# A change to a kernel

A Trainium2 kernel in Tile for eight cores. Each change is traced through the code before it is run; then its result is given, and at the end why.

## The inputs

From the reference program:

~~~python
kernel_name = 'mk_sandwich_d2_jaxref_r8_917bb6'
~~~

The reference program's inputs, by name, type and shape, before any split over the cores:

~~~text
L0_attn_x: bfloat16 [2, 1024, 256]
L0_attn_wq_codes: bfloat16 [256, 2048]
L0_attn_wq_scales: bfloat16 [8, 2048]
L0_attn_bq: bfloat16 [2048]
L0_attn_wk_codes: bfloat16 [256, 2048]
L0_attn_wk_scales: bfloat16 [8, 2048]
L0_attn_bk: bfloat16 [2048]
L0_attn_wv_codes: bfloat16 [256, 2048]
L0_attn_wv_scales: bfloat16 [8, 2048]
L0_attn_bv: bfloat16 [2048]
L0_attn_wo_codes: bfloat16 [2048, 256]
L0_attn_wo_scales: bfloat16 [64, 256]
L0_attn_bo: bfloat16 [256]
L0_ffn_gate_w: bfloat16 [704, 256]
L0_ffn_up_w: bfloat16 [704, 256]
L0_ffn_down_w: bfloat16 [256, 704]
L0_ffn_gate_s: bfloat16 [704]
L0_ffn_up_s: bfloat16 [704]
L0_ffn_down_s: bfloat16 [256]
L1_attn_w_attn: bfloat16 [256, 768]
L1_attn_b_attn: bfloat16 [768]
L1_attn_w_proj: bfloat16 [256, 256]
L1_attn_b_proj: bfloat16 [256]
L1_ffn_gate_w: bfloat16 [16, 256]
L1_ffn_Wg: bfloat16 [16, 256, 128]
L1_ffn_Wu: bfloat16 [16, 256, 128]
L1_ffn_Wd: bfloat16 [16, 128, 256]
L1_ffn_sWg: bfloat16 [256, 256]
L1_ffn_sWu: bfloat16 [256, 256]
L1_ffn_sWd: bfloat16 [256, 256]
~~~

## The kernel

This version passes the check below. Lines that stand in the diff are not repeated here, as marked.

~~~python
import math
from concourse import mybir
import concourse.bass as bass
AF = mybir.ActivationFunctionType
OP = mybir.AluOpType
BF = mybir.dt.bfloat16
F32 = mybir.dt.float32
I32 = mybir.dt.int32
ALL = ("core_a", "core_b", "hbm")
G8 = [list(range(8))]
EPS = 1e-5
def input_shard_spec():
    return {
        "L0_attn_wq_codes": (None, ALL), "L0_attn_wq_scales": (None, ALL), "L0_attn_bq": (ALL,),
        "L0_attn_wk_codes": (None, ALL), "L0_attn_wk_scales": (None, ALL), "L0_attn_bk": (ALL,),
        "L0_attn_wv_codes": (None, ALL), "L0_attn_wv_scales": (None, ALL), "L0_attn_bv": (ALL,),
    }
def kernel(tc, ins, outs):
    nc = tc.nc
    V, S, T, P, SY = nc.vector, nc.scalar, nc.tensor, nc.gpsimd, nc.sync
    x = ins["L0_attn_x"]
    out = outs[0]
    with tc.sbuf_pool(name="cst", bufs=1) as cst, tc.sbuf_pool(name="wk", bufs=2) as wk, \
            tc.sbuf_pool(name="sm", bufs=2) as sm, tc.psum_pool(name="ps", bufs=2) as ps:
        def psS(dt=F32, w=1024):
            return ps.tile([128, w], dt, name="psS", tag="S", bufs=2)
        def psA(shape, dt=F32):
            return ps.tile(shape, dt, name="psA", tag="A", bufs=2)
        def psM(shape, dt=F32):
            return ps.tile(shape, dt, name="psM", tag="M", bufs=2)
        identb = cst.tile([128, 128], BF, name="identb")
        identf = cst.tile([128, 128], F32, name="identf")
        maskb = cst.tile([128, 128], BF, name="maskb")
        onesr = cst.tile([1, 128], BF, name="onesr")
        nhalf = cst.tile([128, 8], F32, name="nhalf")
        P.memset(nhalf[:], -0.5)
        P.memset(identb[:], 0.0)
        P.affine_select(out=identb[:], in_=identb[:], compare_op=OP.not_equal, fill=1.0, base=0,
                        pattern=[[-1, 128]], channel_multiplier=1)
        V.tensor_copy(identf[:], identb[:])
        P.memset(onesr[:], 1.0)
        P.memset(maskb[:], 0.0)
# ... lines 43 to 67 stand in the diff
        gw = ins["L0_ffn_gate_w"]
        SY.dma_start_transpose(out=gT[:], in_=gw[:, :])
        SY.dma_start_transpose(out=uT[:], in_=ins["L0_ffn_up_w"][:, :])
        dw = ins["L0_ffn_down_w"]
        SY.dma_start_transpose(out=dT[:, 0:5, :], in_=dw[:, 0:640])
        SY.dma_start_transpose(out=dT[:, 5, :], in_=dw[:, 576:704])
        rgT = cst.tile([128, 2, 16], BF, name="rgT")
        SY.dma_start_transpose(out=rgT[:], in_=ins["L1_ffn_gate_w"][:, :])
        gsb = cst.tile([128, 704], BF, name="gsb")
        usb = cst.tile([128, 704], BF, name="usb")
        dsb = cst.tile([128, 256], BF, name="dsb")
        SY.dma_start(out=gsb[:], in_=ins["L0_ffn_gate_s"][:].partition_broadcast(128))
# ... lines 80 to 86 stand in the diff
                         in_=ins["L0_attn_wo_scales"][:, :].rearrange("(n r) f -> r n f", r=4)[r, :, :].unsqueeze(0).to_broadcast([32, 16, 256]))
        bor = cst.tile([1, 256], BF, name="bor")
        SY.dma_start(out=bor[:], in_=ins["L0_attn_bo"][:].unsqueeze(0))
        pid = SY.partition_id()
        xo = [cst.tile([128, 256], BF, name=f"xo{b}") for b in range(2)]
        for b in range(2):
            SY.dma_start(out=xo[b][:], in_=x[b, bass.ds(pid * 128, 128), :])
        wa = cst.tile([128, 2, 3, 32], BF, name="wa")
        wav = ins["L1_attn_w_attn"][:, :].rearrange("(n p) (t f) -> p n t f", p=128, t=3)
        for t in range(3):
            SY.dma_start(out=wa[:, :, t, :], in_=wav[:, :, t, bass.ds(pid * 32, 32)])
        bav = ins["L1_attn_b_attn"][:].rearrange("(t f) -> t f", t=3)
        ba = cst.tile([64, 2], BF, name="ba")
        P.memset(ba[:], 0.0)
        for t in range(2):
            for h in range(2):
                SY.dma_start(out=ba[32 * h:32 * h + 16, t:t + 1], in_=bav[t, bass.ds(pid * 32 + 16 * h, 16)].unsqueeze(1))
        bvl = cst.tile([128, 32], BF, name="bvl")
        SY.dma_start(out=bvl[:], in_=bav[2, bass.ds(pid * 32, 32)].partition_broadcast(128))
        wp = cst.tile([128, 2, 256], BF, name="wp")
        SY.dma_start(out=wp[:], in_=ins["L1_attn_w_proj"][:, :].rearrange("(n p) f -> p n f", p=128))
        bpr = cst.tile([1, 256], BF, name="bpr")
        SY.dma_start(out=bpr[:], in_=ins["L1_attn_b_proj"][:].unsqueeze(0))
        Wg = cst.tile([128, 18, 2, 128], BF, name="Wg")
        Wu = cst.tile([128, 18, 2, 128], BF, name="Wu")
        Wd = cst.tile([128, 18, 256], BF, name="Wd")
        for e0 in range(0, 16, 4):
            for (W, nm) in ((Wg, "Wg"), (Wu, "Wu")):
                for c in range(2):
                    SY.dma_start(out=W[:, e0:e0 + 4, c, :],
                                 in_=ins[f"L1_ffn_{nm}"][e0:e0 + 4, c * 128:c * 128 + 128, :].rearrange("e p i -> p e i"))
        for (W, nm) in ((Wg, "sWg"), (Wu, "sWu")):
            for c in range(2):
                SY.dma_start(out=W[:, 16:18, c, :],
# ... lines 121 to 146 stand in the diff
            ve = sm.tile([128, n], F32, name="ve", tag=f"ve{n}")
            V.tensor_scalar(ve[:], mv[:, :, 1], EPS, None, OP.add)
            rs = sm.tile([128, n], F32, name="rs", tag=f"rs{n}")
            P.tensor_tensor(rs[:], ve[:], nhalf[:, 0:n], OP.pow)
            return rs
        def ln_stats(src):
            st = sm.tile([128, 6], F32, name="st")
            V.bn_stats(st[:], src)
            mv = sm.tile([128, 1, 2], F32, name="mv")
            V.bn_aggr(mv[:, 0, :], st[:])
            return mv, rstd_of(mv, 1)
        def ln_apply(dst, src, mv, rs):
            V.tensor_scalar(dst, src, mv[:, 0, 0:1], rs[:, 0:1], OP.subtract, OP.mult)
        def a2a(dst, src, pat, stream, kind):
            with tc.collective(replica_groups=G8, shared_outs=[dst], sems=1, stream=stream) as cc:
# ... lines 162 to 264 stand in the diff
                pu = psM([128, 3, 128])
                for (pp, W) in ((pg, gT), (pu, uT)):
                    for i in range(3):
                        it = g3 * 3 + i
                        i0 = it * 128 if it < 5 else 576
                        for c in range(2):
                            T.matmul(pp[:, i, :], W[:, c, i0:i0 + 128], hT[:, c, :], start=c == 0, stop=c == 1)
                th = sm.tile([128, 3, 128], BF, name="th")
                S.activation(out=th[:], in_=pg[:], func=AF.Tanh, scale=0.5)
# ... lines 274 to 360 stand in the diff
            for c in range(2):
                T.transpose(pt[:, c, :], yv[:, c * 128:c * 128 + 128], identb[:])
            yT = sm.tile([128, 2, 128], BF, name="yT")
            V.tensor_copy(yT[:], pt[:])
            pa = psA([128, 256])
# ... lines 366 to 379 stand in the diff
            hT = sm.tile([128, 2, 128], BF, name="hTm")
# ... lines 381 to 386 stand in the diff
            sg = sm.tile([128, 16], F32, name="sg")
            S.activation(out=sg[:], in_=pr[:], func=AF.Tanh, scale=0.5)
            V.tensor_scalar(sg[:], sg[:], 1.0, 0.5, OP.add, OP.mult)
            m8 = sm.tile([128, 8], F32, name="m8")
            V.max(m8[:], sg[:])
            rp = sm.tile([128, 16], F32, name="rp")
            V.match_replace(rp[:], m8[:], sg[:], 0.0)
            ck = sm.tile([128, 16], F32, name="ck")
            V.tensor_tensor(ck[:], sg[:], rp[:], OP.subtract)
            den = sm.tile([128, 1], F32, name="den")
            V.tensor_reduce(den[:], m8[:], mybir.AxisListType.X, OP.add)
            V.tensor_scalar(den[:], den[:], 1e-6, None, OP.add)
            rd = sm.tile([128, 1], F32, name="rd")
            V.reciprocal(rd[:], den[:])
            cb = sm.tile([128, 16], F32, name="cb")
            V.tensor_scalar(cb[:], ck[:], rd[:, 0:1], 1.25, OP.mult, OP.mult)
            cB = sm.tile([128, 18, 128], BF, name="cB", bufs=1)
            V.memset(cB[:, 16:18, :], 0.5)
            pt = psM([16, 128])
            T.transpose(pt[:], cb[:], identf[:])
            cT = sm.tile([16, 128], BF, name="cT")
            V.tensor_copy(cT[:], pt[:])
            for e4 in range(4):
                pc = psM([128, 4, 128])
# ... lines 411 to 416 stand in the diff
                gu = psS()
                pg = gu[:, 0:n * 128].rearrange("p (e t) -> p e t", e=n)
                pu = gu[:, 512:512 + n * 128].rearrange("p (e t) -> p e t", e=n)
                for (pp, W) in ((pg, Wg), (pu, Wu)):
                    for i in range(n):
                        for c in range(2):
                            T.matmul(pp[:, i, :], W[:, e0 + i, c, :], hT[:, c, :], start=c == 0, stop=c == 1)
                th = sm.tile([128, 4, 128], BF, name="thm")
                S.activation(out=th[:, 0:n, :], in_=pg, func=AF.Tanh, scale=0.5)
                a = sm.tile([128, 4, 128], BF, name="am")
                V.scalar_tensor_tensor(a[:, 0:n, :], th[:, 0:n, :], 1.0, pg, OP.add, OP.mult)
# ... lines 428 to 433 stand in the diff
                T.matmul(pa[:], hh[:, e, :], Wd[:, e, :], start=j == 0, stop=j == 17)
            mv, rs = ln_stats(pa[:])
            t = sm.tile([128, 256], F32, name="t")
# ... lines 437 to 452 stand in the diff
~~~

## The check

Each version is built for the chip and then run in the instruction-level simulator with its race detector on. The run must end, and the outputs must be finite and agree with the reference within bounds. A version can fail by a data race, a semaphore race, a deadlock, NaN or inf, wrong values, a read of memory that it has not written, or a refusal by the build. The simulator fills memory that was never written with NaN and refuses most reads of bytes that still belong to an earlier tile. Tile gives a tile its slot at its first write; tiles of one tag take their slots in the order in which the code first writes them, while other ready work may be reordered; a deadlock over slots is found when the kernel is built.

## Change 1, to the kernel above

~~~diff
--- before.py
+++ after.py
@@ -43,25 +43,35 @@
         P.affine_select(out=maskb[:], in_=maskb[:], compare_op=OP.is_ge, fill=-1e30, base=0,
                         pattern=[[1, 128]], channel_multiplier=-1)
         xb = [cst.tile([128, 8, 256], BF, name=f"xb{b}") for b in range(2)]
-        for hf in range(2):
-            SY.dma_start(out=xb[0][:, hf * 4:hf * 4 + 4, :],
-                         in_=x[0, hf * 512:hf * 512 + 512, :].rearrange("(n p) c -> p n c", p=128))
+        for c4 in range(4):
+            SY.dma_start(out=xb[0][:, c4 * 2:c4 * 2 + 2, :],
+                         in_=x[0, c4 * 256:c4 * 256 + 256, :].rearrange("(n p) c -> p n c", p=128))
         wc, scl = {}, {}
-        for m in ("k", "q", "v"):
+        def load_w(m, e):
             wc[m] = cst.tile([128, 2, 256], BF, name=f"wc{m}")
             scl[m] = cst.tile([128, 2, 256], BF, name=f"scl{m}")
-            S.dma_start(out=wc[m][:], in_=ins[f"L0_attn_w{m}_codes"][:, :].rearrange("(n p) f -> p n f", p=128))
-            for c in range(2):
-                SY.dma_start(out=scl[m][:, c, :],
-                             in_=ins[f"L0_attn_w{m}_scales"][4 * c:4 * c + 4, :].unsqueeze(1).to_broadcast([4, 32, 256]))
+            e.dma_start(out=wc[m][:], in_=ins[f"L0_attn_w{m}_codes"][:, :].rearrange("(n p) f -> p n f", p=128))
+            for c in range(2):
+                e.dma_start(out=scl[m][:, c, :],
+                            in_=ins[f"L0_attn_w{m}_scales"][4 * c:4 * c + 4, :].unsqueeze(1).to_broadcast([4, 32, 256]))
+        load_w("k", S)
+        load_w("q", S)
         bqk = cst.tile([128, 2, 2], BF, name="bqk")
         SY.dma_start(out=bqk[:, 0, :], in_=ins["L0_attn_bq"][:].rearrange("(h d) -> d h", d=128))
         SY.dma_start(out=bqk[:, 1, :], in_=ins["L0_attn_bk"][:].rearrange("(h d) -> d h", d=128))
+        load_w("v", SY)
         bvb = cst.tile([128, 256], BF, name="bvb")
         SY.dma_start(out=bvb[:], in_=ins["L0_attn_bv"][:].partition_broadcast(128))
-        SY.dma_start(out=xb[1][:], in_=x[1, :, :].rearrange("(n p) c -> p n c", p=128))
+        for c4 in range(2):
+            SY.dma_start(out=xb[1][:, c4 * 4:c4 * 4 + 4, :],
+                         in_=x[1, c4 * 512:c4 * 512 + 512, :].rearrange("(n p) c -> p n c", p=128))
         bqkf = cst.tile([128, 2, 2], F32, name="bqkf")
-        V.tensor_copy(bqkf[:], bqk[:])
+        P.tensor_copy(bqkf[:], bqk[:])
+        warm = psM([128, 512])
+        wsrc = cst.tile([128, 512], BF, name="wsrc")
+        P.memset(wsrc[:], 0.0)
+        for _ in range(12):
+            T.matmul(warm[:], identb[:], wsrc[:], start=True, stop=True)
         gT = cst.tile([128, 2, 704], BF, name="gT")
         uT = cst.tile([128, 2, 704], BF, name="uT")
         dT = cst.tile([128, 6, 256], BF, name="dT")
@@ -80,7 +90,7 @@
         SY.dma_start(out=usb[:], in_=ins["L0_ffn_up_s"][:].partition_broadcast(128))
         SY.dma_start(out=dsb[:], in_=ins["L0_ffn_down_s"][:].partition_broadcast(128))
         woc = cst.tile([128, 16, 256], BF, name="woc")
-        wos = wk.tile([128, 16, 256], BF, name="wos", tag="Pt", bufs=4)
+        wos = wk.tile([128, 16, 256], BF, name="wos", tag="Pt", bufs=5)
         SY.dma_start(out=woc[:], in_=ins["L0_attn_wo_codes"][:, :].rearrange("(n p) f -> p n f", p=128))
         for r in range(4):
             SY.dma_start(out=wos[32 * r:32 * r + 32, :, :],
@@ -121,26 +131,29 @@
                              in_=ins[f"L1_ffn_{nm}"][c * 128:c * 128 + 128, :].rearrange("p (e i) -> p e i", e=2))
         SY.dma_start(out=Wd[:, 0:16, :], in_=ins["L1_ffn_Wd"][:, :, :].rearrange("e p f -> p e f"))
         SY.dma_start(out=Wd[:, 16:18, :], in_=ins["L1_ffn_sWd"][:, :].rearrange("(e p) f -> p e f", p=128))
-        w = {}
+        w = wc
         for m in ("k", "q", "v"):
-            w[m] = wc[m]
             V.tensor_tensor(w[m][:], wc[m][:], scl[m][:], OP.mult)
         wo = woc
-        P.tensor_tensor(wo[:], woc[:], wos[:], OP.mult)
-        for c in range(2):
-            P.tensor_tensor(gT[:, c, :], gT[:, c, :], gsb[:], OP.mult)
-            P.tensor_tensor(uT[:, c, :], uT[:, c, :], usb[:], OP.mult)
-        P.tensor_scalar(dsb[:], dsb[:], 0.5, None, OP.mult)
-        for i in range(6):
-            P.tensor_tensor(dT[:, i, :], dT[:, i, :], dsb[:], OP.mult)
         waq = cst.tile([128, 2, 2, 64], BF, name="waq")
-        P.memset(waq[:], 0.0)
-        for h in range(2):
-            P.tensor_copy(waq[:, :, :, 32 * h:32 * h + 16], wa[:, :, 0:2, 16 * h:16 * h + 16])
         baf = cst.tile([64, 2], F32, name="baf")
-        P.tensor_copy(baf[:], ba[:])
         rgTf = cst.tile([128, 2, 16], F32, name="rgTf")
-        P.tensor_copy(rgTf[:], rgT[:])
+        def prep_late():
+            for i in range(16):
+                P.tensor_tensor(wo[:, i, :], woc[:, i, :], wos[:, i, :], OP.mult)
+            for c in range(2):
+                for h in range(2):
+                    f = slice(352 * h, 352 * h + 352)
+                    P.tensor_tensor(gT[:, c, f], gT[:, c, f], gsb[:, f], OP.mult)
+                    P.tensor_tensor(uT[:, c, f], uT[:, c, f], usb[:, f], OP.mult)
+            P.tensor_scalar(dsb[:], dsb[:], 0.5, None, OP.mult)
+            for i in range(6):
+                P.tensor_tensor(dT[:, i, :], dT[:, i, :], dsb[:], OP.mult)
+            P.memset(waq[:], 0.0)
+            for h in range(2):
+                P.tensor_copy(waq[:, :, :, 32 * h:32 * h + 16], wa[:, :, 0:2, 16 * h:16 * h + 16])
+            P.tensor_copy(baf[:], ba[:])
+            P.tensor_copy(rgTf[:], rgT[:])
         rl0 = cst.tile([128, 2, 2, 8], F32, name="rl0")
         rl1 = cst.tile([128, 2, 8, 2], F32, name="rl1")
         def rstd_of(mv, n):
@@ -162,103 +175,136 @@
                 (recv,) = cc.sems
                 inc = cc.remote_dma_broadcast_einops(dst, src, remote_sem=recv, **{kind: pat})
                 cc.wait_inc(recv, inc, acquire=[dst])
-        qT, kT, vA = {}, {}, {}
-        def l0_qkv(b):
+        qT, kT, vA, xTs = {}, {}, {}, {}
+        def l0_ln(b):
             early = b == 0
             xn = xb[b]
             st = sm.tile([128, 8, 6], F32, name="st8", bufs=2)
             mv = sm.tile([128, 8, 2], F32, name="mv8", bufs=2)
+            nm = sm.tile([128, 8], F32, name="nm8", bufs=2)
+            xT = wk.tile([128, 2, 1024], BF, name="xT")
+            xTs[b] = xT
             for hf in range(2):
                 for i in range(hf * 4, hf * 4 + 4):
                     V.bn_stats(st[:, i, :], xb[b][:, i, :])
                     V.bn_aggr(mv[:, i, :], st[:, i, :])
                 rs = rstd_of(mv[:, hf * 4:hf * 4 + 4, :], 4)
+                if early:
+                    V.scalar_tensor_tensor(nm[:, hf * 4:hf * 4 + 4], mv[:, hf * 4:hf * 4 + 4, 0], -1.0, rs[:], OP.mult, OP.mult)
                 for i in range(4):
                     ii = hf * 4 + i
-                    V.tensor_scalar(xn[:, ii, :], xb[b][:, ii, :], mv[:, ii, 0:1], rs[:, i:i + 1], OP.subtract, OP.mult)
-            xT = wk.tile([128, 2, 1024], BF, name="xT")
-            for hf in range(2):
+                    if early and i % 2 == 0:
+                        S.activation(out=xn[:, ii, :], in_=xb[b][:, ii, :], func=AF.Identity,
+                                     scale=rs[:, i:i + 1], bias=nm[:, ii:ii + 1])
+                    else:
+                        V.tensor_scalar(xn[:, ii, :], xb[b][:, ii, :], mv[:, ii, 0:1], rs[:, i:i + 1], OP.subtract, OP.mult)
+                yield 0
                 pt = psM([128, 2, 512], BF)
                 for i in range(4):
                     for c in range(2):
                         T.transpose(pt[:, c, i * 128:i * 128 + 128], xn[:, hf * 4 + i, c * 128:c * 128 + 128], identb[:])
                 if early:
-                    S.copy(xT[:, :, hf * 512:hf * 512 + 512], pt[:])
+                    S.copy(xT[:, 0, hf * 512:hf * 512 + 512], pt[:, 0, :])
+                    V.tensor_copy(xT[:, 1, hf * 512:hf * 512 + 512], pt[:, 1, :])
                 else:
                     V.tensor_copy(xT[:, :, hf * 512:hf * 512 + 512], pt[:])
+                yield 460
             qT[b] = wk.tile([128, 2, 1024], BF, name="qT")
             kT[b] = wk.tile([128, 2, 1024], BF, name="kT")
             vA[b] = wk.tile([128, 8, 2, 130], BF, name="vA")
             P.memset(vA[b][:, :, :, 128:129], 1.0)
-            for h in range(2):
-                for (dst, m, j) in ((kT[b], "k", 1), (qT[b], "q", 0)):
-                    for hf in range(2):
-                        pm = psM([128, 512])
-                        for c in range(2):
-                            T.matmul(pm[:], w[m][:, c, h * 128:h * 128 + 128], xT[:, c, hf * 512:hf * 512 + 512],
-                                     start=c == 0, stop=c == 1)
-                        if early and m == "q":
-                            S.activation(out=dst[:, h, hf * 512:hf * 512 + 512], in_=pm[:], func=AF.Identity,
-                                         bias=bqkf[:, j, h:h + 1])
-                        else:
-                            V.tensor_scalar(dst[:, h, hf * 512:hf * 512 + 512], pm[:], bqkf[:, j, h:h + 1], None, OP.add)
+        def l0_qk(b, h, todo, act=()):
+            for (m, hf) in todo:
+                dst, j = (kT[b], 1) if m == "k" else (qT[b], 0)
+                pm = psM([128, 512])
+                for c in range(2):
+                    T.matmul(pm[:], w[m][:, c, h * 128:h * 128 + 128], xTs[b][:, c, hf * 512:hf * 512 + 512],
+                             start=c == 0, stop=c == 1)
+                if (m, hf) in act:
+                    S.activation(out=dst[:, h, hf * 512:hf * 512 + 512], in_=pm[:], func=AF.Identity,
+                                 bias=bqkf[:, j, h:h + 1])
+                else:
+                    V.tensor_scalar(dst[:, h, hf * 512:hf * 512 + 512], pm[:], bqkf[:, j, h:h + 1], None, OP.add)
+                yield 430
+        def l0_v(b):
             for i2 in range(4):
                 pm = psM([128, 2, 256])
                 for i in range(2):
                     for c in range(2):
-                        T.matmul(pm[:, i, :], xT[:, c, (i2 * 2 + i) * 128:(i2 * 2 + i) * 128 + 128], w["v"][:, c, :],
+                        T.matmul(pm[:, i, :], xTs[b][:, c, (i2 * 2 + i) * 128:(i2 * 2 + i) * 128 + 128], w["v"][:, c, :],
                                  start=c == 0, stop=c == 1)
                 for i in range(2):
                     V.tensor_tensor(vA[b][:, i2 * 2 + i, :, 0:128], pm[:, i, :].rearrange("p (h d) -> p h d", h=2),
                                     bvb[:].rearrange("p (h d) -> p h d", h=2), OP.add)
-        OT, OR = {}, {}
-        def l0_attn(b):
-            sc = 1.0 / math.sqrt(128.0)
-            OT[b] = wk.tile([128, 8, 2, 128], BF, name="OT", bufs=1)
-            for h in range(2):
-                Pt = [wk.tile([128, 4, 1024], BF, name="Pt", bufs=4) for _ in range(2)]
-                for kt in range(8):
-                    s = psS()
-                    for j in range(2):
-                        T.matmul(s[:, j * 512:j * 512 + 512], kT[b][:, h, kt * 128:kt * 128 + 128],
-                                 qT[b][:, h, j * 512:j * 512 + 512], start=True, stop=True)
-                    S.activation(out=Pt[kt // 4][:, kt % 4, :], in_=s[:], func=AF.Exp, scale=sc)
-                for (q0, n) in ((0, 3), (3, 3), (6, 2)):
-                    pa = psA([128, 3, 130])
-                    for i in range(n):
-                        for kt in range(8):
-                            T.matmul(pa[:, i, 0:129], Pt[kt // 4][:, kt % 4, (q0 + i) * 128:(q0 + i) * 128 + 128], vA[b][:, kt, h, 0:129],
-                                     start=kt == 0, stop=kt == 7)
-                    V.reciprocal(rl0[:, b, h, q0:q0 + n], pa[:, 0:n, 128])
-                    on = sm.tile([128, 3, 128], BF, name="on")
-                    V.tensor_tensor(on[:, 0:n, :], pa[:, 0:n, 0:128],
-                                    rl0[:, b, h, q0:q0 + n].unsqueeze(2).to_broadcast([128, n, 128]), OP.mult)
-                    pt = psM([128, 3, 128], BF)
-                    for i in range(n):
-                        T.transpose(pt[:, i, :], on[:, i, :], identb[:])
-                    V.tensor_copy(OT[b][:, q0:q0 + n, h, :], pt[:, 0:n, :])
-            OR[b] = wk.tile([128, 8, 256], BF, name="OR", tag="R8", bufs=4)
+                yield 430
+        OT, OR, Pts = {}, {}, {}
+        SC0 = 1.0 / math.sqrt(128.0)
+        def l0_s(b, h, j):
+            Pts[b, h, j] = wk.tile([128, 8, 512], BF, name="Pt", tag="Pt", bufs=5)
+            for kk in range(4):
+                s = psS()
+                for i in range(2):
+                    kt = kk * 2 + i
+                    T.matmul(s[:, i * 512:i * 512 + 512], kT[b][:, h, kt * 128:kt * 128 + 128],
+                             qT[b][:, h, j * 512:j * 512 + 512], start=True, stop=True)
+                S.activation(out=Pts[b, h, j][:, kk * 2:kk * 2 + 2, :].rearrange("p a q -> p (a q)"), in_=s[:], func=AF.Exp, scale=SC0)
+                yield 480
+        def l0_pv(b, h, j):
+            if (h, j) == (0, 0):
+                OT[b] = wk.tile([128, 8, 2, 128], BF, name="OT", bufs=1)
+            Pt = Pts[b, h, j]
+            for q2 in range(2):
+                pa = psA([128, 2, 130])
+                q0 = j * 4 + q2 * 2
+                for i in range(2):
+                    for kt in range(8):
+                        T.matmul(pa[:, i, 0:129], Pt[:, kt, (q2 * 2 + i) * 128:(q2 * 2 + i) * 128 + 128], vA[b][:, kt, h, 0:129],
+                                 start=kt == 0, stop=kt == 7)
+                    if i == 0:
+                        yield 450
+                V.reciprocal(rl0[:, b, h, q0:q0 + 2], pa[:, :, 128])
+                on = sm.tile([128, 2, 128], BF, name="on")
+                V.tensor_tensor(on[:], pa[:, :, 0:128],
+                                rl0[:, b, h, q0:q0 + 2].unsqueeze(2).to_broadcast([128, 2, 128]), OP.mult)
+                yield 450
+                pt = psM([128, 2, 128], BF)
+                for i in range(2):
+                    T.transpose(pt[:, i, :], on[:, i, :], identb[:])
+                V.tensor_copy(OT[b][:, q0:q0 + 2, h, :], pt[:])
+                yield 110
+        def l0_send(b):
+            OR[b] = wk.tile([128, 8, 256], BF, name="OR", tag="R8", bufs=3)
             a2a(OR[b][:], OT[b][:].rearrange("p s h t -> p s (h t)"), "R p S f -> S p R f", "o", "rearrange")
+            yield 0
         x2, hR = {}, {}
+        def res_ln(a, xin, dst, name):
+            mv, rs = ln_stats(a)
+            z = sm.tile([128, 256], F32, name="z")
+            V.scalar_tensor_tensor(z[:], a, rs[:, 0:1], xin, OP.mult, OP.add)
+            mv2, rs2 = ln_stats(z[:])
+            ln_apply(dst, z[:], mv2, rs2)
+            return z, mv, rs
+        def res_fix(xo_, z, mv, rs):
+            mr = sm.tile([128, 1], F32, name="mr")
+            V.tensor_tensor(mr[:], mv[:, 0, 0:1], rs[:, 0:1], OP.mult)
+            V.tensor_scalar(xo_, z[:], mr[:, 0:1], None, OP.subtract)
         def l0_post(b):
             pa = psA([128, 256])
             T.matmul(pa[:], onesr[:], bor[:], start=True, stop=False)
             for j in range(16):
                 T.matmul(pa[:], OR[b][:, j // 2, (j % 2) * 128:(j % 2) * 128 + 128], wo[:, j, :],
                          start=False, stop=j == 15)
-            mv, rs = ln_stats(pa[:])
-            t = sm.tile([128, 256], F32, name="t")
-            ln_apply(t[:], pa[:], mv, rs)
-            x1 = sm.tile([128, 256], F32, name="x1")
-            V.tensor_tensor(x1[:], t[:], xo[b][:], OP.add)
-            mv, rs = ln_stats(x1[:])
+                if j % 4 == 3:
+                    yield 430
             h = sm.tile([128, 256], BF, name="h")
-            ln_apply(h[:], x1[:], mv, rs)
+            z, mv, rs = res_ln(pa[:], xo[b][:], h[:], "z1")
             pt = psM([128, 2, 128], BF)
             for c in range(2):
                 T.transpose(pt[:, c, :], h[:, c * 128:c * 128 + 128], identb[:])
             hT = sm.tile([128, 2, 128], BF, name="hT")
             V.tensor_copy(hT[:], pt[:])
+            x1 = sm.tile([128, 256], F32, name="x1")
+            yield 110
             hh = sm.tile([128, 6, 128], BF, name="hh")
             for g3 in range(2):
                 pg = psM([128, 3, 128])
@@ -274,87 +320,85 @@
                 a = sm.tile([128, 3, 128], BF, name="a")
                 V.scalar_tensor_tensor(a[:], th[:], 1.0, pg[:], OP.add, OP.mult)
                 V.tensor_tensor(hh[:, g3 * 3:g3 * 3 + 3, :], pu[:], a[:], OP.mult)
+                yield 670
+            res_fix(x1[:], z, mv, rs)
             pa = psA([128, 256])
             for it in range(6):
                 lo = 0 if it < 5 else 64
                 T.matmul(pa[:], hh[lo:128, it, :], dT[lo:128, it, :], start=it == 0, stop=it == 5)
-            mv, rs = ln_stats(pa[:])
-            t = sm.tile([128, 256], F32, name="t")
-            ln_apply(t[:], pa[:], mv, rs)
-            x2[b] = wk.tile([128, 256], F32, name="x2")
-            V.tensor_tensor(x2[b][:], t[:], x1[:], OP.add)
-            mv, rs = ln_stats(x2[b][:])
+            yield 640
             h = sm.tile([128, 256], BF, name="h")
-            ln_apply(h[:], x2[b][:], mv, rs)
+            z, mv, rs = res_ln(pa[:], x1[:], h[:], "z2")
             pt = psM([128, 2, 128], BF)
             for c in range(2):
                 T.transpose(pt[:, c, :], h[:, c * 128:c * 128 + 128], identb[:])
             hT = sm.tile([128, 2, 128], BF, name="hTs")
             V.tensor_copy(hT[:], pt[:])
-            hR[b] = wk.tile([128, 8, 256], BF, name="hR", tag="R8", bufs=4)
+            x2[b] = wk.tile([128, 256], F32, name="x2")
+            hR[b] = wk.tile([128, 8, 256], BF, name="hR", tag="R8", bufs=3)
             a2a(hR[b][:], hT[:].rearrange("p c t -> p (c t)"), "R p f -> S p R f", "h", "repeat")
-        yR = {}
-        SEG = []
-        o = 0
-        for kt in range(8):
-            SEG.append(o)
-            o += 1024 - 128 * kt
-        NCOL = o
-        def l1_attn(b):
-            q = wk.tile([64, 1024], BF, name="q1", tag="qT")
-            k = wk.tile([64, 1024], BF, name="k1", tag="kT")
+            res_fix(x2[b][:], z, mv, rs)
+            yield 110
+        yR, q1, k1, v1, P1 = {}, {}, {}, {}, {}
+        def l1_qkv(b):
+            q = q1[b] = wk.tile([64, 1024], BF, name="q1", tag="qT")
+            k = k1[b] = wk.tile([64, 1024], BF, name="k1", tag="kT")
+            v = v1[b] = wk.tile([128, 8, 2, 18], BF, name="v1")
+            P.memset(v[:, :, :, 16:17], 1.0)
             hv = hR[b][:].rearrange("p r (c t) -> p r c t", c=2)
             for hf in range(2):
-                for (dst, j) in ((q, 0), (k, 1)):
+                for (dst, j) in ((k, 1), (q, 0)):
                     pm = psM([64, 512])
                     for c in range(2):
                         T.matmul(pm[:], waq[:, c, j, :], hv[:, hf * 4:hf * 4 + 4, c, :], start=c == 0, stop=c == 1)
                     V.tensor_scalar(dst[:, hf * 512:hf * 512 + 512], pm[:], baf[:, j:j + 1], None, OP.add)
-            v = wk.tile([128, 8, 2, 18], BF, name="v1")
-            P.memset(v[:, :, :, 16:17], 1.0)
-            pv = psM([128, 8, 32])
-            for r in range(8):
-                for c in range(2):
-                    T.matmul(pv[:, r, :], hv[:, r, c, :], wa[:, c, 2, :], start=c == 0, stop=c == 1)
-            for r in range(8):
-                V.tensor_tensor(v[:, r, :, 0:16], pv[:, r, :].rearrange("p (h d) -> p h d", h=2),
-                                bvl[:].rearrange("p (h d) -> p h d", h=2), OP.add)
-            Pl = [wk.tile([128, NCOL], BF, name=f"Pl{h}", tag="Pt", bufs=4) for h in range(2)]
-            for c0 in range(0, NCOL, 1024):
-                cw = min(1024, NCOL - c0)
-                ss = [psS() for _ in range(2)]
-                for kt in range(8):
-                    lo, hi = max(SEG[kt], c0), min(SEG[kt] + 1024 - 128 * kt, c0 + cw)
-                    while lo < hi:
-                        nx = min(hi, (lo // 512 + 1) * 512)
-                        diag = lo == SEG[kt]
-                        if diag:
-                            for h in range(2):
-                                T.matmul(ss[h][:, lo - c0:lo - c0 + 128], identb[:], maskb[:], start=True, stop=False)
-                        qlo = kt * 128 + lo - SEG[kt]
-                        cuts = [(lo, lo + 128, False), (lo + 128, nx, True)] if diag else [(lo, nx, True)]
-                        for (a0, a1, st) in cuts:
-                            if a0 >= a1:
-                                continue
-                            qq = kt * 128 + a0 - SEG[kt]
-                            for h in range(2):
-                                T.matmul(ss[h][:, a0 - c0:a1 - c0], k[32 * h:32 * h + 16, kt * 128:kt * 128 + 128],
-                                         q[32 * h:32 * h + 16, qq:qq + a1 - a0], start=st, stop=True,
-                                         tile_position=(32 * h, 0))
-                        lo = nx
+                    yield 430
+                pv = psM([128, 4, 32])
+                for r in range(4):
+                    for c in range(2):
+                        T.matmul(pv[:, r, :], hv[:, hf * 4 + r, c, :], wa[:, c, 2, :], start=c == 0, stop=c == 1)
+                V.tensor_tensor(v[:, hf * 4:hf * 4 + 4, :, 0:16], pv[:].rearrange("p r (h d) -> p r h d", h=2),
+                                bvl[:].rearrange("p (h d) -> p h d", h=2).unsqueeze(1).to_broadcast([128, 4, 2, 16]), OP.add)
+                yield 250
+        def l1_s(b, j):
+            P1[b, j] = [wk.tile([128, 4, 2, 512], BF, name="P1", tag="Pt", bufs=5) for _ in range(j + 1)]
+            for kt in range(4 * j + 4):
+                q0 = max(0, kt * 128 - j * 512)
+                wd = 512 - q0
+                diag = kt >= 4 * j
+                s = psS()
                 for h in range(2):
-                    S.activation(out=Pl[h][:, c0:c0 + cw], in_=ss[h][:, 0:cw], func=AF.Exp, scale=0.25)
-            pa = psA([128, 8, 2, 18])
-            for qt in range(8):
+                    if diag:
+                        T.matmul(s[:, h * 512:h * 512 + 128], identb[:], maskb[:], start=True, stop=False)
+                cuts = [(0, 128, False), (128, wd, True)] if diag else [(0, wd, True)]
+                for (a0, a1, st) in cuts:
+                    if a0 < a1:
+                        for h in range(2):
+                            T.matmul(s[:, h * 512 + a0:h * 512 + a1], k1[b][32 * h:32 * h + 16, kt * 128:kt * 128 + 128],
+                                     q1[b][32 * h:32 * h + 16, j * 512 + q0 + a0:j * 512 + q0 + a1], start=st, stop=True,
+                                     tile_position=(32 * h, 0))
+                S.activation(out=P1[b, j][kt // 4][:, kt % 4, :, q0:512], in_=s[:].rearrange("p (h q) -> p h q", h=2)[:, :, 0:wd],
+                             func=AF.Exp, scale=0.25)
+                yield 480
+        yS = {}
+        def l1_pv(b, j):
+            if j == 0:
+                yS[b] = wk.tile([128, 8, 2, 16], BF, name="y")
+            pa = psA([128, 4, 2, 18])
+            for q in range(4):
+                qt = 4 * j + q
                 for h in range(2):
                     for kt in range(qt + 1):
-                        o = SEG[kt] + (qt - kt) * 128
-                        T.matmul(pa[:, qt, h, 0:17], Pl[h][:, o:o + 128], v[:, kt, h, 0:17], start=kt == 0, stop=kt == qt)
-            V.reciprocal(rl1[:, b, :, :], pa[:, :, :, 16])
-            y = wk.tile([128, 8, 2, 16], BF, name="y")
-            V.tensor_tensor(y[:], pa[:, :, :, 0:16], rl1[:, b, :, :].unsqueeze(3).to_broadcast([128, 8, 2, 16]), OP.mult)
-            yR[b] = wk.tile([128, 8, 32], BF, name="yR")
-            a2a(yR[b][:], y[:].rearrange("p s h d -> p s (h d)"), "R p S f -> S p R f", "y", "rearrange")
+                        T.matmul(pa[:, q, h, 0:17], P1[b, j][kt // 4][:, kt % 4, h, q * 128:q * 128 + 128], v1[b][:, kt, h, 0:17],
+                                 start=kt == 0, stop=kt == qt)
+                yield 60 * (qt + 1)
+            V.reciprocal(rl1[:, b, 4 * j:4 * j + 4, :], pa[:, :, :, 16])
+            V.tensor_tensor(yS[b][:, 4 * j:4 * j + 4, :, :], pa[:, :, :, 0:16],
+                            rl1[:, b, 4 * j:4 * j + 4, :].unsqueeze(3).to_broadcast([128, 4, 2, 16]), OP.mult)
+            if j == 1:
+                yR[b] = wk.tile([128, 8, 32], BF, name="yR")
+                a2a(yR[b][:], yS[b][:].rearrange("p s h d -> p s (h d)"), "R p S f -> S p R f", "y", "rearrange")
+            yield 0
         def l1_post(b):
             pt = psM([128, 2, 128], BF)
             yv = yR[b][:].rearrange("p r f -> p (r f)")
@@ -366,14 +410,10 @@
             T.matmul(pa[:], onesr[:], bpr[:], start=True, stop=False)
             for c in range(2):
                 T.matmul(pa[:], yT[:, c, :], wp[:, c, :], start=False, stop=c == 1)
-            mv, rs = ln_stats(pa[:])
-            t = sm.tile([128, 256], F32, name="t")
-            ln_apply(t[:], pa[:], mv, rs)
             x3 = sm.tile([128, 256], F32, name="x3")
-            V.tensor_tensor(x3[:], t[:], x2[b][:], OP.add)
-            mv, rs = ln_stats(x3[:])
-            h = sm.tile([128, 256], F32, name="hf")
-            ln_apply(h[:], x3[:], mv, rs)
+            h = sm.tile([128, 256], F32, name="hf", bufs=1)
+            z, mv, rs = res_ln(pa[:], x2[b][:], h[:], "z3")
+            yield 220
             pt = psM([128, 2, 128])
             for c in range(2):
                 T.transpose(pt[:, c, :], h[:, c * 128:c * 128 + 128], identf[:])
@@ -381,6 +421,8 @@
             V.tensor_copy(hT[:], pt[:])
             hTf = sm.tile([128, 2, 128], F32, name="hTf")
             S.copy(hTf[:], pt[:])
+            res_fix(x3[:], z, mv, rs)
+            yield 500
             pr = psM([128, 16])
             for c in range(2):
                 T.matmul(pr[:], hTf[:, c, :], rgTf[:, c, :], start=c == 0, stop=c == 1)
@@ -411,6 +453,7 @@
                 for i in range(4):
                     T.matmul(pc[:, i, :], identb[0:16, e4 * 4 + i:e4 * 4 + i + 1].to_broadcast([16, 128]), cT[:], start=True, stop=True)
                 S.copy(cB[:, e4 * 4:e4 * 4 + 4, :], pc[:])
+                yield 230
             hh = sm.tile([128, 18, 128], BF, name="hm", bufs=2)
             for e0 in (16, 0, 4, 8, 12):
                 n = 2 if e0 == 16 else 4
@@ -428,6 +471,7 @@
                 a2 = sm.tile([128, 4, 128], BF, name="a2")
                 V.tensor_tensor(a2[:, 0:n, :], pu, a[:, 0:n, :], OP.mult)
                 V.tensor_tensor(hh[:, e0:e0 + n, :], a2[:, 0:n, :], cB[:, e0:e0 + n, :], OP.mult)
+                yield 900
             pa = psA([128, 256])
             order = [16, 17] + list(range(16))
             for j, e in enumerate(order):
@@ -437,16 +481,81 @@
             ln_apply(t[:], pa[:], mv, rs)
             xf = wk.tile([128, 256], BF, name="xf")
             V.tensor_tensor(xf[:], t[:], x3[:], OP.add)
-            xR = wk.tile([128, 8, 256], BF, name="xR", tag="R8", bufs=4)
+            xR = wk.tile([128, 8, 256], BF, name="xR", tag="R8", bufs=3)
             a2a(xR[:], xf[:], "R p f -> S p R f", "x", "repeat")
             SY.dma_start(out=out[b, :, :].rearrange("(r p) f -> p r f", p=128), in_=xR[:])
-        l0_qkv(0)
-        l0_attn(0)
-        l0_post(0)
-        l0_qkv(1)
-        l0_attn(1)
-        l0_post(1)
-        l1_attn(0)
-        l1_attn(1)
-        l1_post(0)
-        l1_post(1)
+        from collections import deque
+        fill = deque()
+        done = set()
+        def add(name, gen):
+            fill.append((name, gen))
+        def pump():
+            name, gen = fill[0]
+            try:
+                return next(gen)
+            except StopIteration:
+                fill.popleft()
+                done.add(name)
+                return 0
+        def need(*names):
+            while not all(n in done for n in names):
+                pump()
+        def run(main, slack=480):
+            budget = 0
+            for _ in main:
+                budget += slack
+                while fill and budget > 0:
+                    budget -= pump()
+        KQ = [("k", 0), ("q", 0), ("k", 1), ("q", 1)]
+        for _ in l0_ln(0):
+            pass
+        for _ in l0_qk(0, 0, KQ[0:3], act=(("q", 0),)):
+            pass
+        add("q00", l0_qk(0, 0, KQ[3:]))
+        add("v0", l0_v(0))
+        run(l0_s(0, 0, 0))
+        prep_late()
+        need("q00")
+        add("qk01", l0_qk(0, 1, KQ))
+        add("pv000", l0_pv(0, 0, 0))
+        run(l0_s(0, 0, 1))
+        need("qk01")
+        add("ln1", l0_ln(1))
+        add("pv001", l0_pv(0, 0, 1))
+        run(l0_s(0, 1, 0))
+        add("qk10", l0_qk(1, 0, KQ))
+        add("pv010", l0_pv(0, 1, 0))
+        run(l0_s(0, 1, 1))
+        need("qk10")
+        add("pv011", l0_pv(0, 1, 1))
+        add("send0", l0_send(0))
+        add("v1", l0_v(1))
+        run(l0_s(1, 0, 0))
+        add("qk11", l0_qk(1, 1, KQ))
+        add("pv100", l0_pv(1, 0, 0))
+        run(l0_s(1, 0, 1))
+        need("qk11")
+        add("post0", l0_post(0))
+        add("pv101", l0_pv(1, 0, 1))
+        run(l0_s(1, 1, 0))
+        add("pv110", l0_pv(1, 1, 0))
+        run(l0_s(1, 1, 1))
+        add("pv111", l0_pv(1, 1, 1))
+        add("send1", l0_send(1))
+        add("l1qkv0", l1_qkv(0))
+        need("l1qkv0")
+        run(l1_s(0, 0))
+        add("post1", l0_post(1))
+        add("l1pv00", l1_pv(0, 0))
+        run(l1_s(0, 1))
+        add("l1pv01", l1_pv(0, 1))
+        need("l1pv01")
+        add("l1qkv1", l1_qkv(1))
+        need("l1qkv1")
+        run(l1_s(1, 0))
+        add("l1pv10", l1_pv(1, 0))
+        add("l1post0", l1_post(0))
+        run(l1_s(1, 1))
+        add("l1pv11", l1_pv(1, 1))
+        add("l1post1", l1_post(1))
+        need("l1post1")
~~~

### Trace

1. Hunks in order.
- xb[0] loads become four 256-row DMAs and xb[1] two; `load_w` moves weight DMAs to S or SY.
- `bqkf` copy moves to P; `warm` (tag M) and `wsrc` (1 KiB) are new, with 12 matmuls.
- `wos` tag Pt goes to bufs=5.
- `w = wc`; P preparation moves into `prep_late`, sliced.
- `l0_qkv` splits into `l0_ln`, `l0_qk`, `l0_v` generators; `nm8` is new; the xT evacuation is split over S and V.
- `l0_attn` becomes `l0_s`, `l0_pv`, `l0_send`; Pt is [128,8,512]; R8 has bufs=3.
- Residual norm becomes `res_ln`/`res_fix` with tile `z`; `hf` gets bufs=1.
- `l1_attn` becomes `l1_qkv`, `l1_s`, `l1_pv`, with P1 tiles in tag Pt.
- A driver with a FIFO `fill`, `pump`, `need`, `run`.

2. Loads. c4=0 reads x rows 0..255 into xb[0][:,0:2,:]; c4=3 reads rows 768..1023 into 6:8. xb[1] takes two 512-row halves. All eight blocks are covered. `load_w` is called for k, q and v, and the scale loop runs after the `wc`/`scl` entries exist. `w = wc` names the same tiles that the in-place product wrote before.

3. `warm`: is an operand unwritten? `identb` is set by P.memset and affine_select, and `P.memset(wsrc[:], 0.0)` precedes. [128,512] fp32 is 2 KiB, one bank, N=512. Every matmul has start=True. Nothing reads it, so its slot frees after the twelfth write, and the slot's next writer is also the tensor engine.

4. PSUM total: S is 2 tiles of 2 banks, A two, M two: 8 banks. New shapes are [128,2,130] fp32 (1040 B), [128,4,2,18] (576 B), [128,4,32] (512 B). Each fits a bank.

5. SBUF, in bytes with 32 B padding. cst: up to `nhalf` 1312, xb 8192, wc and scl 6144, bqk/bvb/bqkf 576, wsrc 1024, gT/uT/dT 8704, rgT 64, gsb/usb/dsb 3328, woc 8192, bor/xo/wa/ba/bvl/wp/bpr 3552, the three W 27648, waq to rl1 928: 69664.
wk: Pt 40960, xT/qT/kT 24576, vA 8320, OT 4096, R8 12288, x2 2048, v1 1152, y/yR/xf 3072: 96512.
sm: statistics and `nm8`, `mr` 1024, on 1024, z 2048, h/hT 2048, x1 2048, hh 3072, th/a 3072, hTs/yT 2048, x3 2048, hf 1024, hTm 1024, hTf 2048, router tiles 704, cB 4608, cT 512, hm 9216, thm/am/a2 6144, t 2048: 45760.
The sum is 211936. The Trainium skill's SBUF page gives about 208 KiB usable. It fits by about 900 bytes, if nothing unprinted takes more; the earlier version summed to 210272. This is tight but closed on the printed figures.

6. `l0_ln(0)`. nm = mean·(-1)·rstd, and the activation gives rs·x + nm = (x-mean)·rstd, equal to the V form. Both per-partition operands are fp32 and written just before. S reads `pt[:,0,:]` and V reads `pt[:,1,:]`, and bf16 [2,512] is 2 KiB, so both share one bank. Could they collide? The PSUM page says such reads on two engines do collide when simultaneous; Tile's bank tracker orders any same-bank pair of two engines within a tensor, which these are.

7. Are scores read before projection? KQ[0:3] is k0, q0, k1. `l0_s(0,0,0)` reads all of kT h=0 and qT columns 0..511: present. `l0_s(0,0,1)` needs q1, covered by `need("q00")`. h=1 follows `need("qk01")`; b=1 follows `need("qk10")` and `need("qk11")`. `ln1` precedes `qk10` in the FIFO, and the lookups of `kT[b]`, `xTs[b]` run only when the generator starts. `v0` precedes `pv000`; `v1` precedes `pv100`.

8. Tag Pt, five slots, first-write order: wos, (0,0,0), (0,0,1), (0,1,0), (0,1,1), then (1,0,0). The sixth needs wos, whose readers are in `prep_late`, already issued. The seventh, (1,0,1), needs (0,0,0): by the end of `need("qk10")` pv000 and pv001 have been pumped, ahead of qk10. The eighth takes (0,0,1). The ninth, (1,1,1), needs (0,1,0): by the end of `need("qk11")` pv010, pv011 and send0 are drained. P1[0,0] takes (0,1,1); P1[0,1] takes two tiles freed before `need("l1qkv0")` ended; P1[1,0] and P1[1,1] take (1,1,0), (1,1,1) and P1[0,0], the last freed by l1pv00, drained by `need("l1pv01")`. No reader is traced after the tile that wants its slot.

9. R8, three slots: OR0, hR0, OR1, then hR1. `post0` has read OR0 before `post1` makes hR1. xR0 needs hR0, read by l1qkv0; xR1 needs OR1, read by post1. OT has one slot: OT[1] first appears in pv100, after send0. The exchange order is the same on all cores.

10. `l0_pv` arithmetic: j=1, q2=1 gives q0=6 and columns 256..511 of the j=1 tile, q tiles 6 and 7. In one bank group i=1 starts after i=0 is complete; the PSUM page says start clears bits, not data. The yield between them lets in only `l0_s`, which uses tag S.

11. `res_ln`: z = a·rstd + xin, while the true residual is z - mean·rstd. The shift is constant along the row, so the second norm is unchanged, and `res_fix` subtracts mean·rstd later. Do `mv`, `rs` (2 slots) survive? `res_ln` makes two; the next `ln_stats` comes after `res_fix`, since the FIFO pumps only its front and the main loops make none. `x1`, `x2[b]`, `x3` are each written by `res_fix` ahead of their reads.

12. `l1_s(b,1)`: kt=0 gives q0=0, wd=512, no mask. kt=4: q0=0, masked, cuts (0,128) and (128,512). kt=7: q0=384, wd=128, and the second cut is empty. The mask opens, the 16-row product adds, then the second cut starts on other columns after the first is complete. Heads h=0 and 1, at different row tiles, write different banks (offsets 0 and 512). The identity product spans all rows, so it shares no array time with the row tile that follows.

13. Is unwritten P1 read? `l1_pv` reads kt ≤ 4j+q at column q·128, and the activation wrote from (kt-4j)·128 ≤ q·128. For j=0 one tile holds kt 0..3. Column 16 of v1 is memset by P, columns 0..15 by V in both halves. Column 17 of pa is not read.

14. `l1_post` in the fill takes psS tiles while `l1_s` does as well, but each finishes its use before yielding. `hf` with one slot is read by transposes before the next call. `prep_late` covers 16 wo blocks, 352+352 = 704 columns, and precedes `post0` and `l1qkv0`. The final `need("l1post1")` empties the FIFO.

15. Weighing. No certain fault emerged. The riskiest access is the reuse of Pt slots by P1 and late score tiles, closed by the `need` calls of step 8. The remaining doubt is the margin of about 900 bytes of step 5. The forecast is a pass.

Verdict before the run: it passes the check (chance of passing: 85 in 100).

### Result

The version passed the check.

## Why change 1 passed

A near version read memory that it had not written, or went out of bounds:

~~~text
concourse.bass_interp.WorkerFailure: Worker process crashed during simulation: 1 (exit code 1), 2 (exit code 1), 3 (exit code 1), 4 (exit code 1), 5 (exit code 1), 6 (exit code 1), 7 (exit code 1), 8 (exit code 1)
Worker 1 raised RuntimeError: Attempt to read data for sbuf tensor kT_307 (id: 57) accessed memory that's uninitialized
(The other workers' errors are in this exception's `raised`, and on stderr.)
~~~

From that version to this one (the hunks that bear on the fault; one other is left out):

~~~diff
--- before.py
+++ after.py
@@ -487,8 +487,18 @@
         from collections import deque
         fill = deque()
-        def drain():
-            while fill:
-                for _ in fill.popleft():
-                    pass
+        done = set()
+        def add(name, gen):
+            fill.append((name, gen))
+        def pump():
+            name, gen = fill[0]
+            try:
+                return next(gen)
+            except StopIteration:
+                fill.popleft()
+                done.add(name)
+                return 0
+        def need(*names):
+            while not all(n in done for n in names):
+                pump()
         def run(main, slack=480):
             budget = 0
@@ -505,34 +512,50 @@
         for _ in l0_qk(0, 0, KQ[0:3], act=(("q", 0),)):
             pass
-        fill.extend([l0_qk(0, 0, KQ[3:]), l0_v(0)])
+        add("q00", l0_qk(0, 0, KQ[3:]))
+        add("v0", l0_v(0))
         run(l0_s(0, 0, 0))
         prep_late()
-        fill.extend([l0_pv(0, 0, 0), l0_qk(0, 1, KQ)])
+        need("q00")
+        add("qk01", l0_qk(0, 1, KQ))
+        add("pv000", l0_pv(0, 0, 0))
         run(l0_s(0, 0, 1))
-        fill.extend([l0_ln(1), l0_pv(0, 0, 1)])
+        need("qk01")
+        add("ln1", l0_ln(1))
+        add("pv001", l0_pv(0, 0, 1))
         run(l0_s(0, 1, 0))
-        fill.extend([l0_qk(1, 0, KQ), l0_pv(0, 1, 0)])
+        add("qk10", l0_qk(1, 0, KQ))
+        add("pv010", l0_pv(0, 1, 0))
         run(l0_s(0, 1, 1))
-        drain()
-        fill.extend([l0_pv(0, 1, 1), l0_send(0), l0_v(1)])
+        need("qk10")
+        add("pv011", l0_pv(0, 1, 1))
+        add("send0", l0_send(0))
+        add("v1", l0_v(1))
         run(l0_s(1, 0, 0))
-        fill.extend([l0_qk(1, 1, KQ), l0_pv(1, 0, 0)])
+        add("qk11", l0_qk(1, 1, KQ))
+        add("pv100", l0_pv(1, 0, 0))
         run(l0_s(1, 0, 1))
-        fill.extend([l0_pv(1, 0, 1), l0_post(0)])
+        need("qk11")
+        add("post0", l0_post(0))
+        add("pv101", l0_pv(1, 0, 1))
         run(l0_s(1, 1, 0))
-        fill.extend([l0_pv(1, 1, 0)])
+        add("pv110", l0_pv(1, 1, 0))
         run(l0_s(1, 1, 1))
-        fill.extend([l0_pv(1, 1, 1), l0_send(1), l1_qkv(0)])
-        drain()
+        add("pv111", l0_pv(1, 1, 1))
+        add("send1", l0_send(1))
+        add("l1qkv0", l1_qkv(0))
+        need("l1qkv0")
         run(l1_s(0, 0))
-        fill.extend([l1_pv(0, 0), l0_post(1)])
+        add("post1", l0_post(1))
+        add("l1pv00", l1_pv(0, 0))
         run(l1_s(0, 1))
-        drain()
-        fill.extend([l1_pv(0, 1), l1_qkv(1)])
-        drain()
+        add("l1pv01", l1_pv(0, 1))
+        need("l1pv01")
+        add("l1qkv1", l1_qkv(1))
+        need("l1qkv1")
         run(l1_s(1, 0))
-        fill.extend([l1_pv(1, 0), l1_post(0)])
+        add("l1pv10", l1_pv(1, 0))
+        add("l1post0", l1_post(0))
         run(l1_s(1, 1))
-        drain()
-        fill.extend([l1_pv(1, 1), l1_post(1)])
-        drain()
+        add("l1pv11", l1_pv(1, 1))
+        add("l1post1", l1_post(1))
+        need("l1post1")
~~~

The easiest place to break is the score pass for head 1: `l0_s(0,1,0)` reads `kT[0]` with h=1, and only `qk01` writes that half. The rule, from the code and the message: a read is ordered behind writes traced before it, so whatever a generator in `fill` has not yet been pumped to write is still unwritten for that read.

In the near version `l0_pv(0, 0, 0)` stood ahead of `l0_qk(0, 1, KQ)`, and `run(l0_s(0, 0, 1))` gave 4×480=1920. The six `l0_pv` yields cost 2×(450+450+110)=2020, so `qk01` never started. No drain followed, so `l0_s(0,1,0)` read the unwritten half. The message names `kT_307` as uninitialized and gives no indices; by the same count no other read of a `kT` tile in that version is traced ahead of its write.

Here `qk01` is added before `pv000`. Its four yields cost 1720, so it ends within the same 1920, and `need("qk01")` pumps whatever would remain. By this count the new order alone would suffice for `qk01` (not run); `need` makes it independent of the yield costs. `need("qk10")` and `need("qk11")` guard batch 1, and there `need("qk11")` cannot be spared: `pv010` and `pv011`, at 2020 each, use up the two budgets of 1920 ahead of `l0_s(1,1,0)`, so `qk11` would not have started.

The trace in hindsight. The forecast was right. Step 7 decided it: it ties each score pass to the `need` ahead of it, including `need("qk01")`, the place where the near version failed. It did not run the budget, which shows `qk01` finishing already in `run(l0_s(0, 0, 1))`. The sums 211936 and 210272 and the Pt and R8 rotations recount correctly. The pass settles the doubt of step 5 over its margin for the build. Step 12's "so it shares no array time with the row tile that follows" is a guess that no printed rule states; the simulator pass does not settle it for the chip.

To carry over. When straight-line code becomes generators pumped by a cost budget, sum the yields queued ahead of each producer against the budget, and check that its consumer is traced after a forced completion such as `need`.
